# A change to a kernel

A Trainium2 kernel in raw Bass. Each change is traced through the code before it is run; then its result is given, and at the end why.

## The inputs

From the reference program:

~~~python
kernel_name = 'mk_cond_resid_d1_seqx_r4_12d635'
_drawn_inputs = setup_inputs
def setup_inputs(seed: int=0):
    np.random.seed(seed)
    _w = jnp.asarray
    def _rec_inputs():
        import jax
        import jax.numpy as jnp
        _rk = jax.random.key(seed)
        x = -7.109e-05 + 0.9999 * jax.random.normal(jax.random.fold_in(_rk, 1), (32, 64, 1024), jnp.float32)
        _lenS = 64 - jax.random.randint(jax.random.fold_in(_rk, 7), (32,), 0, max(1, 64 // 4) + 1, jnp.int32)
        _lenS2 = 64 - jax.random.randint(jax.random.fold_in(_rk, 8), (32,), 0, max(1, 64 // 4) + 1, jnp.int32)
        condB_scale = 0.000342416 + 0.0128191 * jax.random.normal(jax.random.fold_in(_rk, 11), (32,), jnp.float32)
        itok_Bx4096x4096_0_255 = jax.random.randint(jax.random.fold_in(_rk, 12), (32, 1024, 1024), 0, 64, jnp.int32)
        condB_wscale = jax.random.uniform(jax.random.fold_in(_rk, 13), (32,), jnp.float32, 0.0, 0.00091742)
        itok_Bx4096_0_255 = jax.random.randint(jax.random.fold_in(_rk, 15), (32, 1024), 0, 64, jnp.int32)
        condB_bscale = jax.random.uniform(jax.random.fold_in(_rk, 16), (32,), jnp.float32, 0.0, 0.000800939)
        return (x, condB_scale, itok_Bx4096x4096_0_255, condB_wscale, itok_Bx4096_0_255, condB_bscale, _lenS)
    x, condB_scale, itok_Bx4096x4096_0_255, condB_wscale, itok_Bx4096_0_255, condB_bscale, _lenS = _rec_inputs()
    def _L0_cond_setup():
        import jax, jax.numpy as jnp
        import numpy as np
        key = jax.random.key(seed)
        ks = jax.random.split(key, 10)
        N, OUT, IN = (8, 1024, 1024)
        B, S = (8, 512)
        return {'x': jax.random.normal(ks[0], (B, S, IN), dtype=jnp.float32), 'weight': jax.random.normal(ks[1], (OUT, IN), dtype=jnp.float32) * 0.02, 'bias': jax.random.normal(ks[2], (OUT,), dtype=jnp.float32) * 0.02, 'scale': jax.random.normal(ks[3], (N,), dtype=jnp.float32) * 0.01, 'wq': jax.random.randint(ks[4], (N, OUT, IN), 0, 64, dtype=jnp.int32), 'wscale': jax.random.uniform(ks[5], (N,), dtype=jnp.float32) * 0.001, 'wzp': jax.random.randint(ks[6], (N,), 0, 64, dtype=jnp.int32), 'bq': jax.random.randint(ks[7], (N, OUT), 0, 64, dtype=jnp.int32), 'bscale': jax.random.uniform(ks[8], (N,), dtype=jnp.float32) * 0.001, 'bzp': jax.random.randint(ks[9], (N,), 0, 64, dtype=jnp.int32)}
    _L0_cond_all = _L0_cond_setup()
    _L0_cond_in = {k: v for k, v in _L0_cond_all.items() if k in ('weight', 'bias')}
    del _L0_cond_all
    return {'x': x, 'condB_scale': condB_scale, 'itok_Bx4096x4096_0_255': itok_Bx4096x4096_0_255, 'condB_wscale': condB_wscale, 'itok_Bx4096_0_255': itok_Bx4096_0_255, 'condB_bscale': condB_bscale, '_lenS': _lenS, 'L0_cond_weight': _L0_cond_in['weight'], 'L0_cond_bias': _L0_cond_in['bias']}
def setup_inputs(seed=0):
    import zlib
    import numpy as np
    out = dict(_drawn_inputs(seed))
    spreads = {}
    factors = {'condB_scale': 38.424,
     'condB_wscale': 200.0,
     'condB_bscale': 200.0,
     'L0_cond_weight': 200.0,
     'L0_cond_bias': 200.0}
    for name, (base, spread) in spreads.items():
        noise = np.random.default_rng([zlib.crc32(name.encode()), seed]).standard_normal(out[name].shape)
        drawn = base * np.exp(spread * noise) if base else spread * noise
        out[name] = jnp.asarray(drawn.astype(out[name].dtype))
    for name, factor in factors.items():
        out[name] = (out[name] * factor).astype(out[name].dtype)
    return out
~~~

## The kernel

This version passes the check below.

~~~python
from contextlib import ExitStack
import concourse.bass as bass
from concourse import mybir
ALU = mybir.AluOpType
ACT = mybir.ActivationFunctionType
AX = mybir.AxisListType
F32 = mybir.dt.float32
I32 = mybir.dt.int32
P = 128
F = 4
G = P // F
R = 4
H = P // 2
V = 6
LATE = 4
BANK = 512
BIG = 4
RING = 5
X_TILE = 4
def cond_linear_residual(nc: bass.Bass, x, scale, wq, wscale, bq, bscale, zp, weight, bias, out):
    N, OUT, IN = wq.shape
    TOK = x.shape[0] * x.shape[1]
    KT = IN // P
    TT = TOK // P
    QT = BANK // P
    Q = TT // QT
    NB = OUT // P
    SLOT = 2 * IN
    NF = N // F
    BLOCKS = OUT // P - V // 2
    TILES = BLOCKS * NF
    COLS = BLOCKS * P
    PAIRS = Q // 2
    assert Q == 4 and N % F == 0 and TT % X_TILE == 0 and NF > RING + 1 and P == R * G and H == 2 * G and V > 3
    x_rows = x.rearrange("b s k -> (b s) k").rearrange("(p t) k -> p t k", t=TT)
    out_rows = out.rearrange("b s o -> (b s) o").rearrange("(p t) o -> p t o", t=TT)
    ctx = ExitStack()
    with ctx:
        def sb(name, shape, dt=F32):
            return ctx.enter_context(nc.sbuf_tensor(name, shape, dt))
        def sem(name):
            return ctx.enter_context(nc.semaphore(name))
        ring = sb("ring", [P, BIG, 2, SLOT], I32)
        xT = sb("xT", [P, KT, TOK])
        wgt = sb("wgt", [P, IN])
        folded = sb("folded", [P, 2, BANK])
        WT = sb("WT", [P, KT * P])
        yT = sb("yT", [P, BANK])
        y = sb("y", [P, TT, OUT])
        ident = sb("ident", [P, P])
        fold = sb("fold", [P, G])
        group = sb("group", [P, F])
        coef_f = sb("coef_f", [P, NF])
        zp_sum = sb("zp_sum", [P, 1])
        b_cols = sb("b_cols", [P, 3])
        b_coef = sb("b_coef", [P, F])
        b_col = sb("b_col", [P, BLOCKS + V])
        acc = ctx.enter_context(nc.psum_tensor("acc", [P, Q, BANK], F32))
        turn = ctx.enter_context(nc.psum_tensor("turn", [P, 4, BANK], F32))
        tile_loaded = [sem(f"tile_loaded{s}") for s in range(BIG)]
        small_loaded = [sem(f"small_loaded{s}") for s in range(RING)]
        x_loaded = [sem(f"x_loaded{i}") for i in range(TT // X_TILE)]
        wgt_loaded = sem("wgt_loaded")
        stage_loaded = sem("stage_loaded")
        coefs_loaded = sem("coefs_loaded")
        bias_loaded = sem("bias_loaded")
        bscale_loaded = sem("bscale_loaded")
        zeroed = sem("zeroed")
        picked = sem("picked")
        ident_ready = sem("ident_ready")
        resid_in_wgt = sem("resid_in_wgt")
        stage_zeroed = sem("stage_zeroed")
        resid_added = sem("resid_added")
        setup = sem("setup")
        row_ready = sem("row_ready")
        coef_spread = sem("coef_spread")
        coef_ready = sem("coef_ready")
        b_rows_ready = sem("b_rows_ready")
        b_done = sem("b_done")
        b_taken = sem("b_taken")
        x_turned = sem("x_turned")
        xT_ready = sem("xT_ready")
        summed = sem("summed")
        wgt_read = sem("wgt_read")
        w_added = sem("w_added")
        w_folded = sem("w_folded")
        w_turned = sem("w_turned")
        last_multiplied = sem("last_multiplied")
        half_folded = sem("half_folded")
        half_ready = sem("half_ready")
        WT_ready = sem("WT_ready")
        bank_done = sem("bank_done")
        yT_ready = sem("yT_ready")
        y_turned = sem("y_turned")
        banks_free = sem("banks_free")
        stored = sem("stored")
        block = ctx.enter_context(nc.Block())
        BC = OUT // F
        b_rows = folded[:, 0, 0:BC]
        bq_rows = folded[:, 0, BC:2 * BC].bitcast(I32)
        bias_row = WT[0:1, 0:OUT]
        pick = yT[:, 0:P].rearrange("p (a c) -> p a c", a=F)
        def in_row(at, width):
            return yT[0:1, P + at * N:P + at * N + width]
        scale_row, wscale_row, bscale_row = in_row(0, N), in_row(1, N), in_row(2, N)
        zp_row = in_row(3, N).bitcast(I32)
        zp_terms = in_row(4, N)
        coef_row = in_row(5, N + 1)
        b_spread = folded[0:1, 1, 0:3 * N * F].rearrange("p (i n f) -> p i n f", i=3, n=N)
        ones_row = folded[0:1, 1, 3 * N * F:3 * N * F + P]
        coef = acc[:, Q - 1, 0:N + 1]
        b_spread_to = acc[:, Q - 1, 2 * N:2 * N + 3]
        def x_turn(t):
            return turn[:, t % 2 * 2:t % 2 * 2 + 2, :].rearrange("p s f -> p (s f)")
        PART = R * IN // TT
        def big_tile(t):
            return ring[:, t % BIG, :, :].rearrange("p h f -> p (h f)")
        def parted(tile):
            return tile.rearrange("p (t f) -> p t f", f=PART)
        block_W = y[:, :, OUT - PART:OUT]
        def block_W_half(j, h):
            at = (j * IN + h * BANK) // PART
            return y[:, at:at + BANK // PART, OUT - PART:OUT]
        def block_WT():
            return WT[:, :].rearrange("k (j o) -> k j o", o=P)
        def banks_of(n):
            return n * Q
        def halves_of(n):
            return n * 2
        BANKS = banks_of(BLOCKS)
        HALVES = halves_of(BLOCKS)
        first_free = TILES % BIG
        small_places = [(first_free, 0), ((first_free + 1) % BIG, 0), ((first_free + 1) % BIG, 1),
                        ((first_free + 2) % BIG, 0), ((first_free + 2) % BIG, 1)]
        stage = ring[:, first_free, 1, :].bitcast(F32)
        def W(v):
            return ring[:, (first_free + 3) % BIG, v % 2, :].bitcast(F32)
        last_product = W(V)
        def half_of(pairs, s):
            return pairs.rearrange("p (r k) -> p r k", r=2)[:, :, s * (IN // 2):(s + 1) * (IN // 2)]
        def small_tile(s):
            place, half = small_places[s % RING]
            return ring[:, place, half, :]
        def unit_WT(v):
            return (WT if v % 2 else wgt)[:, 0:KT * H].rearrange("k (j o) -> k j o", o=H)
        def unit_yT(b):
            return wgt[:, KT * H:KT * H + BANK] if b else yT[:, :]
        def y_bank(v, b):
            at = COLS + v * H
            return y[:, 2 * b * QT:2 * (b + 1) * QT, at:at + H].rearrange("p (h t) o -> p t h o", h=2)
        def bank(v, b):
            return v % 2 * PAIRS + b
        def as_bank(v, b):
            return acc[:, bank(v, b), :].rearrange("p (t h o) -> p t h o", h=2, o=H)
        def last_bank(q):
            return (bank(V - 1, 0) + q) % Q
        def last_yT(q):
            return unit_yT(q % 2)[:, 0:BANK // 2]
        def last_turned(q):
            return acc[:, last_bank(q), 0:BANK // 2].rearrange("p (t h o) -> p t h o", h=2, o=H)
        def last_y(q):
            return y[:, q * QT:(q + 1) * QT, OUT - H:OUT].rearrange("p (h t) o -> p t h o", h=2)
        def last_added(s):
            return turn[:, (V - 1 + s) % 2, 0:BANK // 2]
        def last_folded(s):
            return folded[:, 0, s * BANK // 2:(s + 1) * BANK // 2]
        def last_w_turned(s):
            return turn[:, 2 + (V - 1 + s) % 2, 0:BANK // 2].rearrange("k (j r c) -> k j r c", r=2, c=G)
        def last_WT(s):
            return unit_WT(V - 1)[:, s * KT // 2:(s + 1) * KT // 2, :].rearrange("k j (c r) -> k j r c", r=2)
        def unit_rows(v):
            return slice(COLS + v * H, COLS + (v + 1) * H)
        @block.sync
        def _(sp):
            for i in range(TT // X_TILE):
                sp.dma_start(y[:, i * X_TILE:(i + 1) * X_TILE, :], x_rows[:, i * X_TILE:(i + 1) * X_TILE, :]
                             ).then_inc(x_loaded[i], 16)
            for t in range(TILES):
                n, i = t // NF, t % NF
                if t >= BIG:
                    sp.wait_ge(summed, t - BIG + 1)
                sp.dma_start(big_tile(t),
                             wq[i:N:NF, n * P:(n + 1) * P, :].rearrange("a (c r) k -> c a (r k)", r=R)
                             ).then_inc(tile_loaded[t % BIG], 16)
                if n and i == BIG - 1:
                    sp.wait_ge(wgt_read, n)
                    sp.dma_start(wgt[:, :], weight[n * P:(n + 1) * P, :]).then_inc(wgt_loaded, 16)
            def load_stage(v):
                sp.dma_start(stage[0:P:F, :], weight[unit_rows(v), :].rearrange("(c r) k -> c (r k)", r=2)
                             ).then_inc(stage_loaded, 16)
            for s in range(V * NF):
                v, i = s // NF, s % NF
                sp.wait_ge(summed, TILES + s - RING + 1 if s >= RING else TILES - BIG + 1 + (s + 1) // 2)
                sp.dma_start(small_tile(s), wq[i:N:NF, unit_rows(v), :].rearrange("a (c r) k -> c a (r k)", r=2)
                             ).then_inc(small_loaded[s % RING], 16)
                if s == 0:
                    sp.wait_ge(stage_zeroed, 1)
                    load_stage(0)
                if i == RING and v + 1 < V:
                    sp.wait_ge(summed, TILES + v * NF + 1)
                    load_stage(v + 1)
            sp.wait_ge(banks_free, BANKS + (V - 2) * PAIRS)
            sp.dma_start(out_rows[:, :, 0:OUT - P], y[:, :, 0:OUT - P]).then_inc(stored, 16)
            for q in range(Q):
                sp.wait_ge(banks_free, BANKS + (V - 1) * PAIRS + q + 1)
                sp.dma_start(out_rows[:, q * QT:(q + 1) * QT, OUT - P:],
                             y[:, q * QT:(q + 1) * QT, OUT - P:]).then_inc(stored, 16)
            sp.wait_ge(stored, 16 * (1 + Q))
        @block.gpsimd
        def _(pool):
            nc.gpsimd.memset(ident[:, :], 0.0).then_inc(zeroed, 1)
            nc.gpsimd.memset(pick, 0.0).then_inc(zeroed, 1)
            nc.gpsimd.memset(ones_row[:, :], 1.0).then_inc(row_ready, 1)
            pool.wait_ge(zeroed, 2)
            nc.gpsimd.affine_select(out=ident[:, :], in_=ident[:, :], compare_op=ALU.not_equal, fill=1.0,
                                    base=0, pattern=[[-1, P]], channel_multiplier=1).then_inc(ident_ready, 1)
            for a in range(F):
                nc.gpsimd.affine_select(out=pick[:, a, :], in_=pick[:, a, :], compare_op=ALU.not_equal, fill=1.0,
                                        base=-a, pattern=[[-F, G]], channel_multiplier=1).then_inc(picked, 1)
            pool.wait_ge(ident_ready, 1)
            for n in range(BLOCKS):
                pool.wait_ge(wgt_loaded, 16 * (n + 1))
                diag = wgt[:, n * P:(n + 1) * P]
                nc.gpsimd.tensor_tensor(diag, diag, ident[:, :], ALU.add).then_inc(resid_in_wgt, 1)
            pool.wait_ge(summed, TILES - BIG + 1)
            nc.gpsimd.memset(stage[:, :], 0.0).then_inc(stage_zeroed, 1)
            for v in range(V):
                pool.wait_ge(stage_loaded, 16 * (v + 1))
                for r in range(2):
                    at = r * IN + COLS + v * H + r
                    diag = stage[:, at:at + H - 1:2]
                    nc.gpsimd.tensor_tensor(diag, diag, ident[:, 0:P:F], ALU.add).then_inc(resid_added, 1)
        @block.vector
        def _(dve):
            dve.wait_ge(picked, F)
            nc.vector.reduce_sum(fold[:, :], pick.rearrange("p a c -> p c a"), axis=AX.X).then_inc(setup, 1)
            nc.vector.reduce_sum(group[:, :], pick, axis=AX.X).then_inc(setup, 1)
            dve.wait_ge(coefs_loaded, 3 * 16)
            nc.vector.tensor_tensor(coef_row[:, 0:N], scale_row[:, :], wscale_row[:, :], ALU.mult).then_inc(row_ready, 1)
            nc.vector.tensor_tensor(zp_terms[:, :], scale_row[:, :], zp_row[:, :], ALU.mult).then_inc(setup, 1)
            dve.wait_ge(setup, 3)
            nc.vector.reduce_sum(coef_row[:, N:N + 1], zp_terms[:, :], axis=AX.X).then_inc(row_ready, 1)
            dve.wait_ge(bscale_loaded, 16)
            for i, row in enumerate((scale_row, bscale_row, zp_row)):
                nc.vector.tensor_copy(b_spread[:, i, :, :],
                                      row[:, :].rearrange("p (n f) -> p n f", f=1).to_broadcast([1, N, F])
                                      ).then_inc(row_ready, 1)
            dve.wait_ge(coef_spread, 1)
            nc.vector.tensor_scalar(coef_f[:, :], coef[:, 0:NF], group[:, 0:1], None, ALU.mult).then_inc(coef_ready, 1)
            nc.vector.tensor_copy(zp_sum[:, :], coef[:, N:N + 1]).then_inc(setup, 1)
            for a in range(1, F):
                dve.wait_ge(coef_ready, a)
                nc.vector.scalar_tensor_tensor(
                    out=coef_f[:, :], in0=coef[:, a * NF:(a + 1) * NF], scalar=group[:, a:a + 1], in1=coef_f[:, :],
                    op0=ALU.mult, op1=ALU.add).then_inc(coef_ready, 1)
            dve.wait_ge(coef_ready, F)
            dve.wait_ge(setup, 4)
            def bias_rows():
                nc.vector.tensor_copy(b_cols[:, :], b_spread_to).then_inc(setup, 1)
                dve.wait_ge(setup, 5)
                nc.vector.tensor_scalar(b_coef[:, :], group[:, :], b_cols[:, 0:1], None, ALU.mult).then_inc(b_rows_ready, 1)
                dve.wait_ge(bias_loaded, 2 * 16)
                nc.vector.tensor_scalar(b_rows, bq_rows, b_cols[:, 1:2], b_cols[:, 2:3],
                                        ALU.mult, ALU.add).then_inc(b_rows_ready, 1)
            for t in range(TILES):
                n, i = t // NF, t % NF
                if t == BIG - 1:
                    bias_rows()
                if i == 0:
                    if n:
                        dve.wait_ge(w_added, halves_of(n))
                    else:
                        dve.wait_ge(x_turned, TT)
                    dve.wait_ge(tile_loaded[t % BIG], 16 * (t // BIG + 1))
                    nc.vector.tensor_scalar(block_W, parted(big_tile(t)), coef_f[:, 0:1], None,
                                            ALU.mult).then_inc(summed, 1)
                else:
                    dve.wait_ge(tile_loaded[t % BIG], 16 * (t // BIG + 1))
                    dve.wait_ge(summed, t)
                    nc.vector.scalar_tensor_tensor(out=block_W, in0=parted(big_tile(t)), scalar=coef_f[:, i:i + 1],
                                                   in1=block_W, op0=ALU.mult, op1=ALU.add).then_inc(summed, 1)
            for s in range(V * NF - 1):
                v, i = s // NF, s % NF
                part = W(v)
                if i == 0:
                    dve.wait_ge(resid_added, 2 * (v + 1))
                    if v >= 2:
                        dve.wait_ge(w_added, HALVES + v - 1)
                    else:
                        dve.wait_ge(summed, TILES)
                dve.wait_ge(small_loaded[s % RING], 16 * (s // RING + 1))
                if i:
                    dve.wait_ge(summed, TILES + s)
                nc.vector.scalar_tensor_tensor(
                    out=part, in0=small_tile(s), scalar=coef_f[:, i:i + 1],
                    in1=part if i else stage[:, :], op0=ALU.mult, op1=ALU.add).then_inc(summed, 1)
            s = V * NF - 1
            dve.wait_ge(w_added, HALVES + V - 1)
            dve.wait_ge(small_loaded[s % RING], 16 * (s // RING + 1))
            for h in range(2):
                nc.vector.tensor_scalar(half_of(last_product, h), half_of(small_tile(s), h),
                                        coef_f[:, NF - 1:NF], None, ALU.mult).then_inc(last_multiplied, 1)
            dve.wait_ge(w_added, HALVES + V + 1)
            nc.vector.tensor_scalar(last_folded(1), last_added(1), zp_sum[:, 0:1], None, ALU.add).then_inc(half_folded, 1)
            dve.wait_ge(w_turned, HALVES + V + 1)
            nc.vector.tensor_copy(last_WT(1), last_w_turned(1)).then_inc(half_ready, 1)
            for q in range(Q):
                dve.wait_ge(y_turned, BANKS + (V - 1) * PAIRS + q + 1)
                nc.vector.tensor_copy(last_y(q), last_turned(q)).then_inc(banks_free, 1)
        @block.tensor
        def _(pe):
            pe.wait_ge(ident_ready, 1)
            for t in range(TT):
                if t == X_TILE:
                    pe.wait_ge(row_ready, 6)
                    for i in range(3):
                        nc.tensor.matmul(b_spread_to[:, i:i + 1], b_spread[:, i, :, :].rearrange("p n f -> p (n f)"),
                                         ones_row[:, 0:1], start=True, stop=True)
                    nc.tensor.matmul(coef, ones_row[:, :], coef_row[:, :], start=True, stop=True).then_inc(coef_spread, 1)
                if t % X_TILE == 0:
                    pe.wait_ge(x_loaded[t // X_TILE], 16)
                if t >= 2:
                    pe.wait_ge(xT_ready, t - 1)
                for k in range(KT):
                    mm = nc.tensor.transpose(x_turn(t)[:, k * P:(k + 1) * P],
                                             y[:, t, k * P:(k + 1) * P], ident[:, :])
                mm.then_inc(x_turned, 1)
            pe.wait_ge(b_rows_ready, 2)
            def bias_of(to, first):
                rows = to.shape[0]
                f, at = first // BC, first % BC
                nc.tensor.matmul(to, b_rows[:, at:at + rows], b_coef[:, f:f + 1], start=True, stop=False)
                return nc.tensor.matmul(to, bias_row[:, first:first + rows], ones_row[:, 0:1], start=False, stop=True)
            for n in range(BLOCKS):
                bias_of(acc[:, 0, n:n + 1], n * P)
            for v in range(V):
                for p0 in range(0, P, H):
                    mm = bias_of(acc[p0:p0 + H, 0, BLOCKS + v:BLOCKS + v + 1], COLS + v * H)
            mm.then_inc(b_done, 1)
            pe.wait_ge(xT_ready, TT)
            pe.wait_ge(setup, 1)
            def add_wgt(n):
                pe.wait_ge(resid_in_wgt, n + 1)
                for h in range(2):
                    if n:
                        pe.wait_ge(w_folded, halves_of(n - 1) + h + 1)
                    for j in range(R):
                        mm = nc.tensor.matmul(turn[j * G:(j + 1) * G, h, :], ident[:, j:P:R],
                                              wgt[:, h * BANK:(h + 1) * BANK], start=True, stop=False)
                mm.then_inc(wgt_read, 1)
            def add_block(n):
                pe.wait_ge(summed, (n + 1) * NF)
                for h in range(2):
                    for j in range(R):
                        mm = nc.tensor.matmul(turn[j * G:(j + 1) * G, h, :], fold[:, :], block_W_half(j, h),
                                              start=False, stop=True)
                    mm.then_inc(w_added, 1)
            def turn_block(n):
                for h in range(2):
                    pe.wait_ge(w_folded, halves_of(n) + h + 1)
                    if n:
                        pe.wait_ge(WT_ready, halves_of(n - 1) + h + 1)
                    for m in range(KT // 2):
                        mm = nc.tensor.transpose(turn[:, 2 + h, m * P:(m + 1) * P], folded[:, h, m * P:(m + 1) * P],
                                                 ident[:, :])
                    mm.then_inc(w_turned, 1)
            def block_back(n, q):
                pe.wait_ge(yT_ready, banks_of(n) + q + 1)
                for t in range(QT):
                    mm = nc.tensor.transpose(acc[:, q, t * P:(t + 1) * P], yT[:, t * P:(t + 1) * P], ident[:, :])
                mm.then_inc(y_turned, 1)
            def keep_warm(n):
                pe.wait_ge(summed, (n + 2) * NF - 1)
                pe.wait_ge(banks_free, banks_of(n) + 1)
                for k in range(4):
                    nc.tensor.matmul(acc[:, 0, :], xT[:, k, 0:P], xT[:, k, 0:BANK], start=True, stop=True)
            def add_w(v):
                pe.wait_ge(summed, TILES + (v + 1) * NF)
                pe.wait_ge(w_folded, HALVES + v - 1)
                for j in range(4):
                    rows = W(v)[:, j % 2 * IN:(j % 2 + 1) * IN].rearrange("p (m h k) -> p h m k", h=2, k=P)
                    mm = nc.tensor.matmul(turn[j * G:(j + 1) * G, v % 2, :], fold[:, :], rows[:, j // 2, :, :],
                                          start=True, stop=True)
                mm.then_inc(w_added, 1)
            def turn_w(v):
                pe.wait_ge(w_folded, HALVES + v + 1)
                pe.wait_ge(WT_ready, HALVES + v - 1)
                for m in range(KT // 2):
                    mm = nc.tensor.transpose(turn[:, 2 + v % 2, m * P:(m + 1) * P], folded[:, 0, m * P:(m + 1) * P],
                                             ident[:, :])
                mm.then_inc(w_turned, 1)
            def turn_back(v, b):
                pe.wait_ge(yT_ready, BANKS + v * PAIRS + b + 1)
                for t in range(QT):
                    mm = nc.tensor.transpose(acc[:, bank(v, b), t * P:(t + 1) * P],
                                             unit_yT(b)[:, t * P:(t + 1) * P], ident[:, :])
                mm.then_inc(y_turned, 1)
            def add_last():
                v = V - 1
                pe.wait_ge(w_folded, HALVES + v)
                pe.wait_ge(summed, TILES + V * NF - 1)
                for s in range(2):
                    add_half(W(v), s, start=True, stop=False)
                for s in range(2):
                    pe.wait_ge(last_multiplied, s + 1)
                    add_half(last_product, s, start=False, stop=True).then_inc(w_added, 1)
            def add_half(of, s, start, stop):
                for j in range(4):
                    rows = of[:, j % 2 * IN:(j % 2 + 1) * IN].rearrange("p (m h k) -> p h m k", h=2, k=P)
                    mm = nc.tensor.matmul(last_added(s)[j * G:(j + 1) * G, :], fold[:, :],
                                          rows[:, j // 2, 2 * s:2 * s + 2, :], start=start, stop=stop)
                return mm
            def turn_last():
                for s in range(2):
                    if s == 0:
                        pe.wait_ge(w_folded, HALVES + V)
                    else:
                        pe.wait_ge(half_folded, 1)
                    for m in range(2):
                        mm = nc.tensor.transpose(turn[:, 2 + (V - 1 + s) % 2, m * P:(m + 1) * P],
                                                 last_folded(s)[:, m * P:(m + 1) * P], ident[:, :])
                    mm.then_inc(w_turned, 1)
            add_wgt(0)
            add_block(0)
            turn_block(0)
            pe.wait_ge(b_taken, 1)
            for n in range(BLOCKS):
                for q in range(Q):
                    if n + 1 == BLOCKS and q == Q - 1:
                        add_w(0)
                    if n:
                        pe.wait_ge(banks_free, banks_of(n - 1) + q + 1)
                    for k in range(KT):
                        if q == 0 and k % (KT // 2) == 0:
                            pe.wait_ge(WT_ready, halves_of(n) + k // (KT // 2) + 1)
                        mm = nc.tensor.matmul(acc[:, q, :], block_WT()[:, k, :], xT[:, k, q * BANK:(q + 1) * BANK],
                                              start=(k == 0), stop=(k == KT - 1))
                    mm.then_inc(bank_done, 1)
                    if q:
                        block_back(n, q - 1)
                if n + 1 < BLOCKS:
                    add_wgt(n + 1)
                    block_back(n, Q - 1)
                    if n + 2 == BLOCKS:
                        keep_warm(n)
                    add_block(n + 1)
                    turn_block(n + 1)
                else:
                    turn_w(0)
                    block_back(n, Q - 1)
            for v in range(V - 1):
                pe.wait_ge(WT_ready, HALVES + v + 1)
                for b in range(PAIRS):
                    pe.wait_ge(banks_free, BANKS + (v - 2) * PAIRS + b + 1)
                    for k in range(KT):
                        if v + 1 < LATE and b and k == KT // 2:
                            add_w(v + 1)
                            turn_back(v, 0)
                        for h in range(2):
                            at = (2 * b + h) * BANK
                            mm = nc.tensor.matmul(acc[h * H:(h + 1) * H, bank(v, b), :], unit_WT(v)[:, k, :],
                                                  xT[:, k, at:at + BANK], start=(k == 0), stop=(k == KT - 1))
                    mm.then_inc(bank_done, 1)
                if v + 1 < LATE:
                    turn_w(v + 1)
                    turn_back(v, 1)
                elif v + 2 < V:
                    add_w(v + 1)
                    turn_back(v, 0)
                    turn_w(v + 1)
                    turn_back(v, 1)
                else:
                    add_last()
                    turn_back(v, 0)
                    turn_last()
                    turn_back(v, 1)
            def back(q):
                pe.wait_ge(yT_ready, BANKS + (V - 1) * PAIRS + q + 1)
                for t in range(QT // 2):
                    mm = nc.tensor.transpose(acc[:, last_bank(q), t * P:(t + 1) * P],
                                             last_yT(q)[:, t * P:(t + 1) * P], ident[:, :])
                mm.then_inc(y_turned, 1)
            pe.wait_ge(WT_ready, HALVES + V)
            for q in range(Q):
                pe.wait_ge(banks_free, BANKS + (V - 3 if q < PAIRS else V - 2) * PAIRS + q % PAIRS + 1)
                for k in range(KT):
                    if q == 0 and k == KT // 2:
                        pe.wait_ge(half_ready, 1)
                    for h in range(2):
                        at = q * BANK + h * (BANK // 2)
                        mm = nc.tensor.matmul(acc[h * H:(h + 1) * H, last_bank(q), 0:BANK // 2],
                                              unit_WT(V - 1)[:, k, :], xT[:, k, at:at + BANK // 2],
                                              start=(k == 0), stop=(k == KT - 1))
                mm.then_inc(bank_done, 1)
                if q:
                    back(q - 1)
            back(Q - 1)
        @block.scalar
        def _(act):
            def row(v):
                return v.rearrange("(a n) -> a n", a=1)
            act.dma_start(scale_row[:, :], row(scale)).then_inc(coefs_loaded, 16)
            act.dma_start(wscale_row[:, :], row(wscale)).then_inc(coefs_loaded, 16)
            act.dma_start(zp_row[:, :], row(zp)).then_inc(coefs_loaded, 16)
            act.dma_start(bscale_row[:, :], row(bscale)).then_inc(bscale_loaded, 16)
            act.dma_start(wgt[:, :], weight[0:P, :]).then_inc(wgt_loaded, 16)
            act.dma_start(bq_rows, bq.rearrange("n (f k) -> (n f) k", f=F)).then_inc(bias_loaded, 16)
            act.dma_start(bias_row, row(bias)).then_inc(bias_loaded, 16)
            for t in range(TT):
                act.wait_ge(x_turned, t + 1)
                nc.scalar.copy(xT[:, :, t * P:(t + 1) * P],
                               x_turn(t).rearrange("k (j p) -> k j p", p=P)).then_inc(xT_ready, 1)
            act.wait_ge(b_done, 1)
            nc.scalar.copy(b_col[:, :], acc[:, 0, 0:BLOCKS + V]).then_inc(b_taken, 1)
            act.wait_ge(b_taken, 1)
            act.wait_ge(setup, 4)
            def take_folded_block(n):
                for h in range(2):
                    act.wait_ge(w_added, halves_of(n) + h + 1)
                    if n:
                        act.wait_ge(w_turned, halves_of(n - 1) + h + 1)
                    nc.scalar.activation(folded[:, h, :], turn[:, h, :], ACT.Identity,
                                         bias=zp_sum[:, 0:1]).then_inc(w_folded, 1)
            def take_block(n):
                for h in range(2):
                    act.wait_ge(w_turned, halves_of(n) + h + 1)
                    nc.scalar.copy(
                        block_WT()[:, h * KT // 2:(h + 1) * KT // 2, :].rearrange("k j (c r) -> k j r c", r=R),
                        turn[:, 2 + h, :].rearrange("k (j r c) -> k j r c", r=R, c=G)).then_inc(WT_ready, 1)
            def take_block_product(n, q):
                act.wait_ge(bank_done, banks_of(n) + q + 1)
                if n or q:
                    act.wait_ge(y_turned, banks_of(n) + q)
                nc.scalar.activation(yT[:, :], acc[:, q, :], ACT.Identity, bias=b_col[:, n:n + 1]).then_inc(yT_ready, 1)
            def take_block_result(n, q):
                act.wait_ge(y_turned, banks_of(n) + q + 1)
                nc.scalar.copy(y[:, q * QT:(q + 1) * QT, n * P:(n + 1) * P],
                               acc[:, q, :].rearrange("p (t o) -> p t o", o=P)).then_inc(banks_free, 1)
            def take_folded(v):
                act.wait_ge(w_added, HALVES + v + 1)
                act.wait_ge(w_turned, HALVES + v)
                nc.scalar.activation(folded[:, 0, :], turn[:, v % 2, :], ACT.Identity,
                                     bias=zp_sum[:, 0:1]).then_inc(w_folded, 1)
            def take_w(v):
                act.wait_ge(w_turned, HALVES + v + 1)
                nc.scalar.copy(unit_WT(v).rearrange("k j (c r) -> k j r c", r=2),
                               turn[:, 2 + v % 2, :].rearrange("k (j r c) -> k j r c", r=2, c=G)).then_inc(WT_ready, 1)
            def take_product(v, b):
                act.wait_ge(bank_done, BANKS + v * PAIRS + b + 1)
                act.wait_ge(y_turned, BANKS + ((v - 1) * PAIRS + b + 1 if v else 0))
                nc.scalar.activation(unit_yT(b), acc[:, bank(v, b), :], ACT.Identity,
                                     bias=b_col[:, BLOCKS + v:BLOCKS + v + 1]).then_inc(yT_ready, 1)
            def take_result(v, b):
                act.wait_ge(y_turned, BANKS + v * PAIRS + b + 1)
                nc.scalar.copy(y_bank(v, b), as_bank(v, b)).then_inc(banks_free, 1)
            take_folded_block(0)
            take_block(0)
            for n in range(BLOCKS):
                take_block_product(n, 0)
                for q in range(1, Q - 1):
                    take_block_product(n, q)
                    take_block_result(n, q - 1)
                if n + 1 == BLOCKS:
                    take_folded(0)
                take_block_product(n, Q - 1)
                if n + 1 == BLOCKS:
                    take_w(0)
                take_block_result(n, Q - 2)
                take_block_result(n, Q - 1)
                if n + 1 < BLOCKS:
                    take_folded_block(n + 1)
                    take_block(n + 1)
            for v in range(V - 1):
                take_product(v, 0)
                if v + 1 < LATE:
                    take_folded(v + 1)
                    take_product(v, 1)
                    take_w(v + 1)
                elif v + 2 < V:
                    take_product(v, 1)
                    take_folded(v + 1)
                    take_w(v + 1)
                else:
                    take_product(v, 1)
                    act.wait_ge(w_added, HALVES + V)
                    act.wait_ge(w_turned, HALVES + V - 1)
                    nc.scalar.activation(last_folded(0), last_added(0), ACT.Identity,
                                         bias=zp_sum[:, 0:1]).then_inc(w_folded, 1)
                    act.wait_ge(w_turned, HALVES + V)
                    nc.scalar.copy(last_WT(0), last_w_turned(0)).then_inc(WT_ready, 1)
                take_result(v, 0)
                take_result(v, 1)
            for q in range(Q):
                act.wait_ge(y_turned, BANKS + ((V - 1) * PAIRS + q - 1 if q >= 2 else (V - 2) * PAIRS + q + 1))
                act.wait_ge(bank_done, BANKS + (V - 1) * PAIRS + q + 1)
                nc.scalar.activation(last_yT(q), acc[:, last_bank(q), 0:BANK // 2], ACT.Identity,
                                     bias=b_col[:, BLOCKS + V - 1:BLOCKS + V]).then_inc(yT_ready, 1)
_INS = ['x', 'condB_scale', 'itok_Bx4096x4096_0_255', 'condB_wscale', 'itok_Bx4096_0_255', 'condB_bscale',
        '_lenS', 'L0_cond_weight', 'L0_cond_bias']
_OUTS = [((32, 64, 1024), 'float32')]
def kernel(**inputs):
    import numpy as _np
    import concourse.bacc as _bacc
    from concourse import mybir as _mybir
    from concourse.bass_utils import run_bass_kernel_spmd as _run
    nc = _bacc.Bacc("TRN2", target_bir_lowering=False, num_devices=1)
    arrays, args = {}, []
    for name in _INS:
        a = _np.ascontiguousarray(inputs[name])
        arrays[f"in_{name}_dram"] = a
        args.append(nc.dram_tensor(f"in_{name}_dram", a.shape, _mybir.dt.from_np(a.dtype), kind="ExternalInput").ap())
    for i, (shape, dtype) in enumerate(_OUTS):
        dt = _mybir.dt.from_np(_np.dtype(dtype))
        args.append(nc.dram_tensor(f"out_{i}_dram", shape, dt, kind="ExternalOutput").ap())
    cond_linear_residual(nc, *args)
    r = _run(nc, [arrays], core_ids=[0])
    got = tuple(r.results[0][f"out_{i}_dram"] for i in range(len(_OUTS)))
    return got[0]
~~~

## The check

Each version is built for the chip and then run in the instruction-level simulator with its race detector on. The run must end, and the outputs must be finite and agree with the reference within bounds. A version can fail by a data race, a semaphore race, a deadlock, NaN or inf, wrong values, a read of memory that it has not written, or a refusal by the build. The simulator fills memory that was never written with NaN and refuses most reads of bytes that still belong to an earlier tile.

## Change 1, to the kernel above

~~~diff
--- before.py
+++ after.py
@@ -93,6 +93,8 @@
         yT_ready = sem("yT_ready")
         y_turned = sem("y_turned")
         banks_free = sem("banks_free")
+        final_ready = sem("final_ready")
+        final_back = sem("final_back")
         stored = sem("stored")
         block = ctx.enter_context(nc.Block())
         BC = OUT // F
@@ -158,6 +160,12 @@
             return unit_yT(q % 2)[:, 0:BANK // 2]
         def last_turned(q):
             return acc[:, last_bank(q), 0:BANK // 2].rearrange("p (t h o) -> p t h o", h=2, o=H)
+        def final_half(of, s):
+            return of[:, s * P:(s + 1) * P]
+        def final_turned(s):
+            return turn[:, s, 0:P].rearrange("p (h o) -> p h o", h=2)
+        def final_y(s):
+            return y[:, (Q - 1) * QT:, OUT - H:OUT].rearrange("p (h t) o -> p t h o", h=2)[:, s, :, :]
         def last_y(q):
             return y[:, q * QT:(q + 1) * QT, OUT - H:OUT].rearrange("p (h t) o -> p t h o", h=2)
         def last_added(s):
@@ -199,13 +207,23 @@
                 if i == RING and v + 1 < V:
                     sp.wait_ge(summed, TILES + v * NF + 1)
                     load_stage(v + 1)
+            def store(q, start, stop):
+                sp.dma_start(out_rows[:, q * QT:(q + 1) * QT, start:stop],
+                             y[:, q * QT:(q + 1) * QT, start:stop]).then_inc(stored, 16)
             sp.wait_ge(banks_free, BANKS + (V - 2) * PAIRS)
-            sp.dma_start(out_rows[:, :, 0:OUT - P], y[:, :, 0:OUT - P]).then_inc(stored, 16)
-            for q in range(Q):
-                sp.wait_ge(banks_free, BANKS + (V - 1) * PAIRS + q + 1)
-                sp.dma_start(out_rows[:, q * QT:(q + 1) * QT, OUT - P:],
-                             y[:, q * QT:(q + 1) * QT, OUT - P:]).then_inc(stored, 16)
-            sp.wait_ge(stored, 16 * (1 + Q))
+            store(2, 0, OUT - P)
+            store(1, 0, OUT - P)
+            sp.wait_ge(banks_free, BANKS + (V - 1) * PAIRS)
+            store(3, 0, OUT - H)
+            sp.wait_ge(banks_free, BANKS + (V - 1) * PAIRS + 1)
+            store(0, 0, OUT)
+            sp.wait_ge(banks_free, BANKS + (V - 1) * PAIRS + 2)
+            store(1, OUT - P, OUT)
+            sp.wait_ge(banks_free, BANKS + (V - 1) * PAIRS + 3)
+            store(2, OUT - P, OUT)
+            sp.wait_ge(banks_free, BANKS + (V - 1) * PAIRS + 5)
+            store(3, OUT - H, OUT)
+            sp.wait_ge(stored, 7 * 16)
         @block.gpsimd
         def _(pool):
             nc.gpsimd.memset(ident[:, :], 0.0).then_inc(zeroed, 1)
@@ -304,9 +322,18 @@
             nc.vector.tensor_scalar(last_folded(1), last_added(1), zp_sum[:, 0:1], None, ALU.add).then_inc(half_folded, 1)
             dve.wait_ge(w_turned, HALVES + V + 1)
             nc.vector.tensor_copy(last_WT(1), last_w_turned(1)).then_inc(half_ready, 1)
-            for q in range(Q):
+            def take_last(q):
                 dve.wait_ge(y_turned, BANKS + (V - 1) * PAIRS + q + 1)
                 nc.vector.tensor_copy(last_y(q), last_turned(q)).then_inc(banks_free, 1)
+            take_last(0)
+            take_last(1)
+            dve.wait_ge(bank_done, BANKS + (V - 1) * PAIRS + Q)
+            dve.wait_ge(y_turned, BANKS + (V - 1) * PAIRS + Q - 2)
+            nc.vector.tensor_scalar(final_half(last_yT(Q - 1), 1), final_half(acc[:, last_bank(Q - 1), :], 1),
+                                    b_col[:, BLOCKS + V - 1:BLOCKS + V], None, ALU.add).then_inc(final_ready, 1)
+            take_last(2)
+            dve.wait_ge(final_back, 2)
+            nc.vector.tensor_copy(final_y(1), final_turned(1)).then_inc(banks_free, 1)
         @block.tensor
         def _(pe):
             pe.wait_ge(ident_ready, 1)
@@ -494,7 +521,12 @@
                 mm.then_inc(bank_done, 1)
                 if q:
                     back(q - 1)
-            back(Q - 1)
+            pe.wait_ge(WT_ready, HALVES + V)
+            pe.wait_ge(half_folded, 1)
+            pe.wait_ge(yT_ready, BANKS + (V - 1) * PAIRS + Q)
+            nc.tensor.transpose(turn[:, 0, 0:P], final_half(last_yT(Q - 1), 0), ident[:, :]).then_inc(final_back, 1)
+            pe.wait_ge(final_ready, 1)
+            nc.tensor.transpose(turn[:, 1, 0:P], final_half(last_yT(Q - 1), 1), ident[:, :]).then_inc(final_back, 1)
         @block.scalar
         def _(act):
             def row(v):
@@ -593,8 +625,11 @@
             for q in range(Q):
                 act.wait_ge(y_turned, BANKS + ((V - 1) * PAIRS + q - 1 if q >= 2 else (V - 2) * PAIRS + q + 1))
                 act.wait_ge(bank_done, BANKS + (V - 1) * PAIRS + q + 1)
-                nc.scalar.activation(last_yT(q), acc[:, last_bank(q), 0:BANK // 2], ACT.Identity,
+                width = BANK // 2 if q + 1 < Q else P
+                nc.scalar.activation(last_yT(q)[:, 0:width], acc[:, last_bank(q), 0:width], ACT.Identity,
                                      bias=b_col[:, BLOCKS + V - 1:BLOCKS + V]).then_inc(yT_ready, 1)
+            act.wait_ge(final_back, 1)
+            nc.scalar.copy(final_y(0), final_turned(0)).then_inc(banks_free, 1)
 _INS = ['x', 'condB_scale', 'itok_Bx4096x4096_0_255', 'condB_wscale', 'itok_Bx4096_0_255', 'condB_bscale',
         '_lenS', 'L0_cond_weight', 'L0_cond_bias']
 _OUTS = [((32, 64, 1024), 'float32')]
~~~

### Trace

1. Hunks in diff order.
 - New semaphores `final_ready` and `final_back`.
 - New views: `final_half` (128 columns of a 256-column strip), `final_turned(s)` in `turn` bank s, `final_y(s)` in `y`.
 - Sync queue: one large store and four small ones become seven stores with waits on `banks_free`.
 - Vector: the loop of four `last_y` copies becomes `take_last(0)`, `take_last(1)`, a biased add of half of the last bank, `take_last(2)`, and a copy of `final_turned(1)`.
 - Tensor: `back(Q - 1)` becomes two transposes into `turn` banks 0 and 1, counted by `final_back`.
 - Scalar: the q=3 activation narrows to 128 columns, and a copy of `final_turned(0)` is added that increments `banks_free`.

2. Constants: OUT=1024, TT=16, QT=4, Q=4, V=6, BLOCKS=5, PAIRS=2, BANKS=20, HALVES=10, COLS=640, H=64. Unit 4 covers columns 896 to 960, unit 5 columns 960 to 1024. `last_bank(q)` = (1*2+0+q)%4, that is 2, 3, 0, 1.

3. Shapes of the new views. `final_turned(s)` is [128, 2, 64]. `last_y(3)` rearranges t indices 12..15 as (h t) into `p t h o`, so index s picks t=s: h=0 gives 12+s, h=1 gives 14+s, shape [128, 2, 64]. The old strip for q=3 holds two transposes t=0,1, each laid out as (h o), and `last_turned` splits (t h o). Transposing half s alone gives exactly t=s. The mapping agrees.

4. Do the seven stores cover the output? Quarter 0: columns 0..1024 once. Quarter 1: 0..896 and 896..1024. Quarter 2: the same. Quarter 3: 0..960 and 960..1024. Seven stores make 7*16 on `stored`, and the last wait is for 112. Nothing is missing.

5. Do the early store waits suffice? The first is 20+8=28: units 0 to 3 done, columns below 896. `store(3, 0, OUT - H)` waits for 30, unit 4 done, columns below 960. `y[..., OUT-PART:OUT]`, the old `block_W`, has PART=4*1024/16=256, columns 768..1024. Those were scratch for the blocks, and the part that these stores read is overwritten by results of units 2 to 4 before these waits are met. These closed counts all come from Scalar increments alone, provided that no later increment can arrive early; step 9 takes that up.

6. Reuse of `turn` banks 0 and 1. `last_added(s)` is bank (5+s)%2: s=0 in bank 1, read by Scalar; s=1 in bank 0, read by Vector. The Tensor queue waits `WT_ready` >= 16, which Scalar increments in `last_WT(0)`, after `last_folded(0)` whose own increment of `w_folded` was needed for the transposes that `last_WT(0)` awaited. Bank 1 is therefore free. `half_folded` >= 1 follows the Vector read of bank 0. Both are safe, and both transposes write fp32 from fp32.

7. Strip `last_yT(3)` = `unit_yT(1)[:, 0:256]`, in `wgt`. Its earlier reader is `back(1)`, counted by `y_turned` 20+10+2=32. Scalar at q=3 waits 30+3-1=32; Vector waits 30+4-2=32. Scalar writes columns 0..127, Vector 128..255, so the writes are disjoint. `b_col` was written by Scalar long before, and the Vector engine reaches it behind `bank_done`, which the biased chain precedes. `yT_ready` target 20+10+4=34 is Scalar's fourth last strip, and `final_ready` covers the Vector half.

8. Is the read of the product bank shared? Scalar reads `acc[:, last_bank(3), 0:128]` after `bank_done` 34 and `y_turned` 32; Vector reads columns 128..255 of the same bank 1 of `acc` after the same two counts. Nothing orders the two reads. `take_last(1)` needs only `y_turned` 32, issued before the q=3 matmuls, so Vector is normally idle when `bank_done` reaches 34, and both begin together. The Trainium skill (PSUM page) says that two engines on one bank and quadrant at once collide, a ScalarE read with a VectorE read included, columns disjoint or not. On the chip this is a fault. A checker that tracks only accesses with a write among them would not report it, since two reads do not conflict as data.

9. Who increments `banks_free` after 30? Vector in `take_last(0)`, `take_last(1)`, `take_last(2)` and the copy of `final_turned(1)`; Scalar in `nc.scalar.copy(final_y(0), final_turned(0)).then_inc(banks_free, 1)`. Sync waits for 31 before `store(0, 0, OUT)`, for 32 before `store(1, ...)`, for 33 before `store(2, OUT - P, OUT)`, and for 35 at the end.
 Can Scalar's increment arrive before `take_last(2)`'s? Scalar's copy waits `final_back` >= 1. That is the first final transpose, which waits `WT_ready`, `half_folded` and `yT_ready` 34. None of these is behind `take_last(2)`.

10. Look for an indirect order. `final_ready` gates only the second transpose, so it does not hold back `final_back` 1. Tensor's q=2,3 waits are `banks_free` 20+8+1=29 and 30, no help. Scalar at q=3 waits `y_turned` 32, which Tensor increments without any of the last Vector copies. So Scalar's increment is unordered with all of `take_last(0)`, `take_last(1)` and `take_last(2)`.
 Concretely for 33: `back(2)` raises `y_turned` to 33, then the first final transpose follows at once on Tensor. Vector copies 256 columns out of PSUM for `take_last(2)` while Scalar copies 128. Either may land third. If Scalar is third, `store(2, OUT - P, OUT)` reads columns 960..1024 of quarter 2 while Vector still writes them.
 The wait of 33 can be met by different increments. The former code had only Vector's four, in queue order, above 30.

11. Other places, briefly. The final wait of 35 needs all five increments, so the last store is sound. There is no cycle: Vector waits on `bank_done` 34 and `y_turned` 32, both reachable without its later copies; `back(2)` needs only Scalar's `yT_ready` 33.

12. Weighing. The ambiguous waits on `banks_free` 31 to 33 exist in the code on every schedule, as an ordering that is absent, and a detector of semaphore races meets them directly. The read-with-read on one `acc` bank comes slightly earlier in time, but is reported only if the checker counts two reads as a bank conflict. A data race on `y` at `store(2, ...)` is the other face of the same missing order. The forecast is a semaphore race, with a data race or bank conflict as the next most likely report.

Verdict before the run: it fails with a semaphore race (chance of passing: 5 in 100).

### Result

The version failed with a data race.

~~~text
PsumBankConflict: PSUM bank conflict (core 0): DVE READ(acc) and the earlier Activation READ(acc) both use PSUM bank 1, partitions 0-31, and nothing orders them: the earlier instruction is Activation instruction #120 and engine DVE is only synchronized with Activation instructions through #118.
Prior Instruction I-1949 : ACT Activation wait:S[bank_done]>=34 out=[dt.float32@wgt_set+512:[[1024, 128], [1, 128]]] in=[dt.float32@acc_set+512:[[2048, 128], [1, 128]], dt.float32@b_col_set+10:[[11, 128], [1, 1]], 1, 0] func=ActivationFunctionType.Identity  update:S[yT_ready]++1
Current Instruction I-625 : DVE TensorScalarPtr wait:S[y_turned]>=32 out=[dt.float32@wgt_set+640:[[1024, 128], [1, 128]]] in=[dt.float32@acc_set+640:[[2048, 128], [1, 128]], dt.float32@b_col_set+10:[[11, 128], [1, 1]]] op0=AluOpType.add reverse0=False op1=AluOpType.bypass reverse1=False apply_transpose=False is_tensor_scalar_addr=False is_scalar_tensor_tensor=False is_tensor_tensor_scan=False negate_second_output=False  update:S[final_ready]++1
~~~

## Trying a fix

Step 8 found it: Activation #120 reads `acc_set+512` and DVE I-625 reads `acc_set+640`, both bank 1; synchronization through #118 leaves them unordered. DVE must wait for `yT_ready` 34. Steps 9 and 10 found the second slip: Scalar's copy needs its own semaphore instead of `banks_free`.

~~~diff
--- before.py
+++ after.py
@@ -96,4 +96,5 @@
         final_ready = sem("final_ready")
         final_back = sem("final_back")
+        final_taken = sem("final_taken")
         stored = sem("stored")
         block = ctx.enter_context(nc.Block())
@@ -222,5 +223,6 @@
             sp.wait_ge(banks_free, BANKS + (V - 1) * PAIRS + 3)
             store(2, OUT - P, OUT)
-            sp.wait_ge(banks_free, BANKS + (V - 1) * PAIRS + 5)
+            sp.wait_ge(banks_free, BANKS + (V - 1) * PAIRS + 4)
+            sp.wait_ge(final_taken, 1)
             store(3, OUT - H, OUT)
             sp.wait_ge(stored, 7 * 16)
@@ -328,5 +330,5 @@
             take_last(0)
             take_last(1)
-            dve.wait_ge(bank_done, BANKS + (V - 1) * PAIRS + Q)
+            dve.wait_ge(yT_ready, BANKS + (V - 1) * PAIRS + Q)
             dve.wait_ge(y_turned, BANKS + (V - 1) * PAIRS + Q - 2)
             nc.vector.tensor_scalar(final_half(last_yT(Q - 1), 1), final_half(acc[:, last_bank(Q - 1), :], 1),
@@ -630,5 +632,5 @@
                                      bias=b_col[:, BLOCKS + V - 1:BLOCKS + V]).then_inc(yT_ready, 1)
             act.wait_ge(final_back, 1)
-            nc.scalar.copy(final_y(0), final_turned(0)).then_inc(banks_free, 1)
+            nc.scalar.copy(final_y(0), final_turned(0)).then_inc(final_taken, 1)
 _INS = ['x', 'condB_scale', 'itok_Bx4096x4096_0_255', 'condB_wscale', 'itok_Bx4096_0_255', 'condB_bscale',
         '_lenS', 'L0_cond_weight', 'L0_cond_bias']
~~~

`yT_ready` 34 comes after Scalar's read and, through Scalar's wait, after `bank_done` 34. Scalar needs no later Vector work there, so no cycle arises. Above 30 only Vector raises `banks_free`, up to 34, and `final_taken` covers the other quarter-3 copy. The remaining risk is an unseen conflict in the reused `turn` banks or strided `y` writes; the recounted waits and disjoint t indices make that unlikely. Chance of passing: 91 in 100.

The patched version passed the check.

The run confirms that no report remains once Vector waits for `yT_ready` 34 and Scalar's copy raises `final_taken` instead of `banks_free`; the patched version was not run on a chip. The patch cures the fault by ordering the two reads, and gives up their overlap; the two final copies stay on two engines. Scalar could instead do both halves in queue order. No run tested the `final_taken` hunks alone or reported the `banks_free` fault, so their need rests on the code.

## Why change 1 failed

The deciding rule goes by bank and 32-partition quadrant: two engines that access one PSUM bank in the same quadrant need an order, even if both only read and their columns are disjoint. The PSUM page of the Trainium skill gives it. Before the change one Scalar activation read all 256 columns.

A chip would be harmed whenever the two reads overlap: the page reports `PSUM_COLLISION` and mostly wrong read data.

The trace in hindsight. Step 8 found the exact pair, bank and missing order, and cited the rule. Its remark that "A checker that tracks only accesses with a write among them would not report it" is true of such a checker, but nothing showed that this checker is one. The slip is in step 12, which ranked the reports as if it probably were. The result files a PSUM bank conflict under data races, and the page step 8 cites counts a ScalarE read against a VectorE read, so the trace had no ground to set the read pair aside. Step 12 also granted that this read "comes slightly earlier in time" and still ranked it second.

Steps 9 and 10 hold by the code: Scalar's copy waits only `final_back` >= 1, so its `banks_free` increment is not ordered with `take_last(2)`. The failing run stopped before any report of it, so whether the checker would object was not shown.

To carry over. When a change splits the evacuation of one PSUM bank between Scalar and Vector and both touch the same 32-partition quadrant, check that something orders the two instructions, even if both only read and their columns are disjoint.
